# A change to a kernel

A Trainium2 kernel in Tile for eight cores. Each change is traced through the code before it is run; then its result is given, and at the end why.

## The inputs

From the reference program:

~~~python
kernel_name = 'mk_cond_seq_d1_seqx_r4_ce6ba9'
~~~

The reference program's inputs, by name, type and shape, before any split over the cores:

~~~text
x: bfloat16 [8, 256, 256]
cond_1024: bfloat16 [8, 256]
L0_cond_w_qkv: bfloat16 [256, 768]
L0_cond_b_qkv: bfloat16 [768]
L0_cond_w_proj: bfloat16 [256, 256]
L0_cond_b_proj: bfloat16 [256]
L0_cond_w_ada: bfloat16 [256, 1536]
L0_cond_b_ada: bfloat16 [1536]
L0_cond_w1: bfloat16 [256, 1024]
L0_cond_b1: bfloat16 [1024]
L0_cond_w2: bfloat16 [1024, 256]
L0_cond_b2: bfloat16 [256]
~~~

## The kernel

This version passes the check below.

~~~python
from contextlib import ExitStack
import concourse.bass as bass
from concourse import mybir
from concourse.kernels.custom_comms.operand import get_peer_info
from concourse.libnrt import PhysicalAddress
from concourse.masks import make_identity
F32 = mybir.dt.float32
BF16 = mybir.dt.bfloat16
ALU = mybir.AluOpType
ACT = mybir.ActivationFunctionType
AX = mybir.AxisListType
def input_shard_spec():
    return {
        "x": (("core_a", "core_b", "hbm"), None, None),
        "cond_1024": (("core_a", "core_b", "hbm"), None),
    }
def kernel(tc, ins, outs):
    nc = tc.nc
    x = ins["x"]
    cond = ins["cond_1024"]
    w_qkv, b_qkv = ins["L0_cond_w_qkv"], ins["L0_cond_b_qkv"]
    w_proj, b_proj = ins["L0_cond_w_proj"], ins["L0_cond_b_proj"]
    w_ada, b_ada = ins["L0_cond_w_ada"], ins["L0_cond_b_ada"]
    w1, b1 = ins["L0_cond_w1"], ins["L0_cond_b1"]
    w2, b2 = ins["L0_cond_w2"], ins["L0_cond_b2"]
    out = outs[0]
    EPS = 1e-6
    C, H, D, FF = 256, 16, 16, 1024
    mm = nc.tensor.matmul
    with (
        tc.sbuf_pool(name="const", bufs=1) as cp,
        tc.sbuf_pool(name="work", bufs=1) as wp,
        tc.sbuf_pool(name="pt", bufs=8) as ptp,
        tc.psum_pool(name="ps_s", bufs=3) as psS,
        tc.psum_pool(name="ps_m", bufs=1) as psM,
        tc.manual_schedule(),
        ExitStack() as stack,
    ):
        xt = cp.tile([128, 2, C], BF16, name="xt")
        ct = cp.tile([128, 2], BF16, name="ct")
        wa = [cp.tile([128, 2, n], BF16, name=f"wa{i}") for i, n in enumerate((512, 256, 512, 256))]
        wa_off = (0, 512, 768, 1280)
        wq = cp.tile([128, 2, 768], BF16, name="wq")
        wpr = cp.tile([128, 2, C], BF16, name="wpr")
        w1t = cp.tile([128, 2, FF], BF16, name="w1t")
        w2t = cp.tile([128, 8, C], BF16, name="w2t")
        ba = cp.tile([128, 128], BF16, name="ba")
        bq = cp.tile([128, 128], BF16, name="bq")
        b1t = cp.tile([128, 128], BF16, name="b1t")
        bp = cp.tile([128, C], BF16, name="bp")
        b2t = cp.tile([128, C], BF16, name="b2t")
        ones = cp.tile([128, 128], BF16, name="ones")
        zer = cp.tile([128, 512], BF16, name="zer")
        ident = cp.tile([128, 128], BF16, name="ident")
        mhalf = cp.tile([128, 2], F32, name="mhalf")
        pmask = cp.tile([128, 2], F32, name="pmask")
        vaug = wp.tile([128, 2, H, D + 1], BF16, name="vaug")
        st = [wp.tile([128, 9], F32, name=f"st{i}") for i in range(4)]
        tp0 = psS.tile([128, 2, 512], F32, name="tp0", tag="s")
        k0 = psS.tile([128, 2, 512], F32, name="k0", tag="s")
        tp1 = psS.tile([128, 2, 512], F32, name="tp1", tag="s")
        pm = [psM.tile([128, 512], F32, name=f"pm{i}") for i in range(2)]
        wada_v = w_ada.rearrange("(p j) n -> p j n", j=2)
        def load_wa(i):
            nc.sync.dma_start(out=wa[i][:], in_=wada_v[:, :, wa_off[i] : wa_off[i] + wa[i].shape[2]])
        def row(ap):
            return ap.rearrange("(o n) -> o n", o=1)
        def rows(ap):
            return ap.rearrange("(c p) -> c p", p=128)
        def pick(c, n=128):
            return ident[:, c : c + 1].broadcast_to([128, n])
        res = [wp.tile([128, C], BF16, name=f"resb{j}") for j in range(2)]
        every = [wp.tile([128, 8, C], BF16, name=f"every{j}") for j in range(2)]
        out_v = out.rearrange("b (p j) c -> p j b c", j=2)
        BODY = (mybir.EngineType.PE, mybir.EngineType.Activation, mybir.EngineType.DVE, mybir.EngineType.Pool)
        ENGINES = (mybir.EngineType.Pool, mybir.EngineType.SP)
        NARM = 256
        def send(j):
            for arm in tc.SwitchCoreId(ENGINES, n=NARM):
                rank = arm.logical % 8
                chip = [PhysicalAddress(arm.pa.node_id, arm.pa.rid, pnc) for pnc in range(8)]
                root = next(pa for pa in chip if pa.to_logical() % 8 == 0)
                masks = {pa.to_logical() % 8: get_peer_info(pa, root).peer_dma_mask for pa in chip}
                if j == 0 and rank == 0:
                    coll.wait_entry_barrier(synchronizes=[])
                if rank == 0:
                    nc.sync.dma_start(out=out_v[:, j, 0, :], in_=res[j][:])
                    coll.wait_inc(coll.sems[j], sum(masks[r].bit_count() for r in range(1, 8)), acquire=[every[j][:, 1:, :]])
                    nc.sync.dma_start(out=out_v[:, j, 1:, :], in_=every[j][:, 1:, :])
                else:
                    coll.remote_dma(
                        every[j][:, rank, :],
                        res[j][:],
                        remote_sem=coll.sems[j],
                        pid=root.pnc,
                        routing_id=root.rid,
                        dma_engine_mask=masks[rank],
                    )
        nc.vector.memzero(bq[:])
        nc.vector.memzero(ba[:])
        nc.sync.dma_start(out=xt[:], in_=x[0].rearrange("(p j) c -> p j c", j=2))
        nc.scalar.dma_start(out=ct[:], in_=cond[0].rearrange("(p j) -> p j", j=2))
        load_wa(0)
        nc.sync.dma_start(out=wq[:], in_=w_qkv.rearrange("(k p) n -> p k n", p=128))
        nc.vector.memzero(zer[:])
        nc.gpsimd.dma_start(out=ba[0:12, :], in_=rows(b_ada))
        nc.gpsimd.dma_start(out=bq[0:6, :], in_=rows(b_qkv))
        make_identity(nc, ident[:])
        nc.vector.memset(mhalf[:], -0.5)
        for i in range(4):
            nc.vector.memset(st[i][:, 6:8], 0.0)
            nc.vector.memset(st[i][:, 8:9], C * EPS)
        nc.vector.memset(ones[:], 1.0)
        nc.vector.memzero(bp[:])
        nc.vector.memzero(b1t[:])
        nc.vector.memzero(b2t[:])
        nc.vector.memset(vaug[:, :, :, D : D + 1], 1.0)
        for i in (2, 1, 3):
            load_wa(i)
        nc.sync.dma_start(out=wpr[:], in_=w_proj.rearrange("(k p) n -> p k n", p=128))
        nc.sync.dma_start(out=bp[0:1, :], in_=row(b_proj))
        nc.sync.dma_start(out=w2t[:], in_=w2.rearrange("(k p) n -> p k n", p=128))
        nc.sync.dma_start(out=b2t[0:1, :], in_=row(b2))
        nc.sync.dma_start(out=b1t[0:8, :], in_=rows(b1))
        nc.sync.dma_start(out=w1t[:], in_=w1.rearrange("(k p) n -> p k n", p=128))
        def dummy(n, ps):
            for _ in range(n):
                mm(ps, zer[:, 0:128], zer[:], start=True, stop=True)
        dummy(7, pm[1][:])
        touched = {}
        def bank(tile, b, inst):
            for o in touched.get((tile, 1 - b), ()):
                if o.ins.engine == inst.ins.engine:
                    continue
                tc.declare_no_dep(inst.ins, o.ins, reason="other PSUM bank of the tile")
            touched.setdefault((tile, b), []).append(inst)
            return inst
        coll = stack.enter_context(tc.collective(replica_groups=[list(range(8))], shared_outs=[every[0][:], every[1][:]], sems=2))
        en = wp.tile([128, 2], F32, name="en")
        sc = wp.tile([128, 2], BF16, name="sc")
        mv1 = wp.tile([128, 2, 2], F32, name="mv1")
        rs1 = wp.tile([128, 2], F32, name="rs1")
        xc = wp.tile([128, 2, C], BF16, name="xc")
        nc.scalar.activation(en[:], ct[:], ACT.Exp, scale=-1.0)
        for j in range(2):
            nc.vector.bn_stats(st[j][:, 0:6], xt[:, j, :])
        nc.vector.tensor_scalar(en[:], en[:], 1.0, None, ALU.add)
        for j in range(2):
            nc.vector.bn_aggr(mv1[:, j, :], st[j][:])
        nc.vector.reciprocal(en[:], en[:])
        nc.gpsimd.tensor_tensor(rs1[:], mv1[:, :, 1], mhalf[:], ALU.pow)
        nc.vector.tensor_tensor(sc[:], ct[:], en[:], ALU.mult)
        for j in range(2):
            nc.vector.tensor_scalar(xc[:, j, :], xt[:, j, :], mv1[:, j, 0:1], None, ALU.subtract)
        idv = ident[:].rearrange("p (s e d) -> p s e d", s=4, e=2)
        for e in range(2):
            nc.vector.tensor_reduce(pmask[:, e : e + 1], idv[:, :, e, :], AX.XY, ALU.add)
        def mod_mm(i, c0, ps, main):
            if not main:
                mm(ps, ba[:], ident[:, c0 : c0 + 4], start=True, stop=False, skip_group_check=True)
                return
            for col in range(4):
                for j in range(2):
                    mm(ps[:, col : col + 1], wa[i][:, j, col * 128 : (col + 1) * 128], sc[:, j : j + 1], start=False, stop=(j == 1), skip_group_check=True)
        def mod_evac(ps, name):
            m = wp.tile([128, 4], F32, name=name)
            nc.vector.tensor_copy(m[:, 0:2], ps[:, 0:2])
            nc.vector.tensor_scalar(m[:, 2:4], ps[:, 2:4], 1.0, None, ALU.add)
            return m
        def gate_mm(i, c0, ps, first):
            for b in range(2):
                mm(ps[:, b * 128 : (b + 1) * 128], pick(c0 + b), ba[:], start=(first and b == 0), stop=False, skip_group_check=True)
            for j in range(2):
                mm(ps, sc[:, j : j + 1].broadcast_to([128, 128]), wa[i][:, j, :], start=False, stop=(j == 1), skip_group_check=True)
        q0 = [pm[0][:, 0:128], tp1[:, 0, 128:256]]
        k1, q1 = pm[1][:, 0:256], pm[1][:, 256:512]
        def acc(ps, lhs, rhs, stop):
            return mm(ps, lhs, rhs, start=False, stop=stop, skip_group_check=True)
        def preset(ps, t, n, start):
            return mm(ps, bq[:], pick(t, n), start=start, stop=False, skip_group_check=True)
        mod_mm(0, 0, pm[1][:, 0:4], False)
        mod_mm(0, 0, pm[1][:, 0:4], True)
        for kc in range(2):
            bank("k0", kc, preset(k0[:, kc, 0:128], 2, 128, True))
        preset(q0[0], 0, 128, True)
        diag = wp.tile([128, 2, 128], BF16, name="diag")
        hT = wp.tile([128, 2, 256], BF16, name="hT")
        for j, tp in enumerate((tp0, tp1)):
            if j == 1:
                mod1 = mod_evac(pm[1][:, 0:4], "mod1")
            nc.vector.tensor_scalar(diag[:, j, :], ident[:], rs1[:, j : j + 1], None, ALU.mult)
            for cc in range(2):
                bank(f"tp{j}", cc, mm(tp[:, cc, 0:128], xc[:, j, cc * 128 : (cc + 1) * 128], diag[:, j, :], start=True, stop=True))
        for j, tp in enumerate((tp0, tp1)):
            js = slice(j * 128, (j + 1) * 128)
            bank(f"tp{j}", 0, nc.vector.tensor_scalar(hT[:, 0, js], tp[:, 0, 0:128], mod1[:, 2:3], mod1[:, 0:1], ALU.mult, ALU.add))
            bank(f"tp{j}", 1, nc.scalar.activation(hT[:, 1, js], tp[:, 1, 0:128], ACT.Identity, bias=mod1[:, 1:2], scale=mod1[:, 3:4]))
        preset(k1, 3, 256, True)
        preset(q1, 1, 256, False)
        qT = wp.tile([128, 2, 256], BF16, name="qT")
        kTm = wp.tile([128, 2, 2, 256], BF16, name="kTm")
        def w_k(t, k):
            return wq[:, k, 256 + t * 128 : 384 + t * 128]
        def w_q(t, k):
            return wq[:, k, t * 128 : (t + 1) * 128]
        for j in range(2):
            js = slice(j * 128, (j + 1) * 128)
            if j == 1:
                bank("tp1", 0, preset(q0[1], 0, 128, True))
            for k in range(2):
                bank("k0", j, acc(k0[:, j, 0:128], w_k(0, k), hT[:, k, js], k == 1))
            for k in range(2):
                m = acc(q0[j], w_q(0, k), hT[:, k, js], k == 1)
                if j == 1:
                    bank("tp1", 0, m)
        for k in range(2):
            acc(k1, w_k(1, k), hT[:, k, :], k == 1)
        for k in range(2):
            acc(q1, w_q(1, k), hT[:, k, :], k == 1)
        def k_evac(out, ps, n):
            return nc.vector.tensor_tensor(out, ps.unsqueeze(1).broadcast_to([128, 2, n]), pmask[:].unsqueeze(2).broadcast_to([128, 2, n]), ALU.mult)
        bank("k0", 0, k_evac(kTm[:, 0, :, 0:128], k0[:, 0, 0:128], 128))
        nc.scalar.copy(qT[:, 0, 0:128], q0[0])
        bank("k0", 1, k_evac(kTm[:, 0, :, 128:256], k0[:, 1, 0:128], 128))
        bank("tp1", 0, nc.vector.tensor_copy(qT[:, 0, 128:256], q0[1]))
        pts = {}
        def scores(j, t):
            ss = [psS.tile([128, 2, 2, 2, 128], F32, name="s", tag="s") for _ in range(2)]
            for kc in range(2):
                for e in range(2):
                    for a in range(4):
                        lo = 32 * a
                        mm(
                            ss[a // 2][:, a % 2, e, kc, :],
                            kTm[lo : lo + 32, t, e, kc * 128 : (kc + 1) * 128],
                            qT[lo : lo + 32, t, j * 128 : (j + 1) * 128],
                            start=True,
                            stop=True,
                            tile_position=(lo, 0),
                        )
            for half in range(2):
                pt = ptp.tile([128, 2, 2, 2, 128], BF16, name="pt")
                if (j, t, half) == (1, 1, 1):
                    for a in range(2):
                        nc.scalar.activation(pt[:, a], ss[half][:, a], ACT.Exp, scale=0.25)
                else:
                    nc.scalar.activation(pt[:], ss[half][:], ACT.Exp, scale=0.25)
                pts[(j, t, half)] = pt
        rz = wp.tile([128, 2, 2, 8, 1], F32, name="rz")
        attn = [wp.tile([128, 2, 8, D], BF16, name=f"attn{j}") for j in range(2)]
        attnT = [wp.tile([128, 2, 128], BF16, name=f"attnT{j}") for j in range(2)]
        def av_slot(j, t):
            return pm[(t + j) % 2][:, 0:136].rearrange("p (h d) -> p h d", h=8)
        def values(j, t, half):
            av = av_slot(j, t)
            pt = pts[(j, t, half)]
            for a in range(2):
                for e in range(2):
                    hh = 2 * (2 * half + a) + e
                    for kc in range(2):
                        mm(av[:, hh, :], pt[:, a, e, kc, :], vaug[:, kc, 8 * t + hh, :], start=(kc == 0), stop=(kc == 1))
        def recip(j, t):
            av = av_slot(j, t)
            nc.vector.reciprocal(rz[:, j, t], av[:, :, D : D + 1])
        def scale_av(j, t):
            av = av_slot(j, t)
            nc.vector.tensor_tensor(attn[j][:, t, :, :], av[:, :, 0:D], rz[:, j, t].broadcast_to([128, 8, D]), ALU.mult)
        def normalize(j, t):
            recip(j, t)
            scale_av(j, t)
        def attn_T(j, t, b):
            tpa = pm[b][:, 192:256].bitcast(BF16)
            nc.tensor.transpose(tpa, attn[j][:, t, :, :].rearrange("p h d -> p (h d)"), ident[:])
            nc.vector.tensor_copy(attnT[j][:, t, :], tpa)
        hT2 = [wp.tile([128, 2, 128], BF16, name=f"hT2{j}") for j in range(2)]
        ge = [wp.tile([128, 8, 128], BF16, name=f"ge{j}") for j in range(2)]
        diag2 = wp.tile([128, 2, 128], BF16, name="diag2")
        xc2 = wp.tile([128, 2, C], BF16, name="xc2")
        hps = {}
        def rstd(out, var):
            nc.gpsimd.tensor_tensor(out, var, mhalf[:, 0:1], ALU.pow)
        def hp_alloc(j):
            hps[j] = psS.tile([128, 8, 128], F32, name="hp", tag="s")
        def mlp1_bias(j, hf):
            cs = slice(4 * hf, 4 * hf + 4)
            pk = ident[:, cs].unsqueeze(2).broadcast_to([128, 4, 128])
            bank(f"hp{j}", hf, mm(hps[j][:, cs, :], b1t[:], pk, start=True, stop=False, skip_group_check=True))
        def mlp1(j, lo, hi):
            for k in range(2):
                for c in range(lo, hi):
                    bank(f"hp{j}", c // 4, mm(hps[j][:, c, :], w1t[:, k, c * 128 : (c + 1) * 128], hT2[j][:, k, :], start=False, stop=(k == 1), skip_group_check=True))
        def gelu(j, hf):
            bank(f"hp{j}", hf, nc.scalar.activation(ge[j][:, 4 * hf : 4 * hf + 4, :], hps[j][:, 4 * hf : 4 * hf + 4, :], ACT.Gelu_apprx_tanh))
        g12 = wp.tile([128, 2, C], F32, name="g12")
        g1, g2 = g12[:, 0, :], g12[:, 1, :]
        wpg = wp.tile([128, 2, C], BF16, name="wpg")
        bpg = wp.tile([128, C], BF16, name="bpg")
        w2g = wp.tile([128, 8, C], BF16, name="w2g")
        b2g = wp.tile([128, C], BF16, name="b2g")
        scores(0, 0)
        k_evac(kTm[:, 1], k1, 256)
        nc.vector.tensor_copy(qT[:, 1, :], q1)
        for kc in range(2):
            ps = pm[0][:, kc * 256 : (kc + 1) * 256]
            for b in range(2):
                mm(ps[:, b * 128 : (b + 1) * 128], pick(4 + b), bq[:], start=(kc == 0 and b == 0), stop=False, skip_group_check=True)
            for k in range(2):
                mm(ps, hT[:, k, kc * 128 : (kc + 1) * 128], wq[:, k, 512:768], start=False, stop=(k == 1), skip_group_check=True)
        nc.vector.tensor_copy(vaug[:, :, :, 0:D], pm[0][:].rearrange("p (k h d) -> p k h d", k=2, h=H))
        gate_mm(1, 4, pm[1][:, 0:256], True)
        nc.vector.tensor_copy(g1, pm[1][:, 0:256])
        nc.vector.tensor_tensor(bpg[:], bp[:], g1, ALU.mult)
        scores(0, 1)
        dummy(2, pm[0][:])
        gate_mm(3, 10, pm[1][:, 256:512], True)
        nc.vector.tensor_copy(g2, pm[1][:, 256:512])
        nc.vector.tensor_tensor(b2g[:], b2t[:], g2, ALU.mult)
        g1b, g2b = (g.unsqueeze(1).broadcast_to([128, 2, C]) for g in (g1, g2))
        def fold_w2(eng, q):
            eng.tensor_tensor(w2g[:, 2 * q : 2 * q + 2, :], w2t[:, 2 * q : 2 * q + 2, :], g2b, ALU.mult)
        nc.gpsimd.tensor_tensor(wpg[:], wpr[:], g1b, ALU.mult)
        for q in range(3):
            fold_w2(nc.gpsimd, q)
        mod_mm(2, 6, pm[0][:, 480:484], False)
        mod_mm(2, 6, pm[0][:, 480:484], True)
        values(0, 0, 0)
        values(0, 0, 1)
        normalize(0, 0)
        mod2 = mod_evac(pm[0][:, 480:484], "mod2")
        scores(1, 0)
        values(0, 1, 0)
        attn_T(0, 0, 0)
        values(0, 1, 1)
        normalize(0, 1)
        r0 = pm[0][:, 256:512]
        x1 = wp.tile([128, C], F32, name="x1")
        for t in range(2):
            mm(r0, attnT[0][:, t, :], wpg[:, t, :], start=(t == 0), stop=(t == 1), skip_group_check=True)
            if t == 0:
                mm(r0, ones[:], bpg[:], start=False, stop=False, skip_group_check=True)
                attn_T(0, 1, 1)
                scores(1, 1)
        nc.vector.tensor_tensor(x1[:], r0, xt[:, 0, :], ALU.add)
        ls0_mv = wp.tile([128, 2], F32, name="ls0_mv")
        ls0_rs = wp.tile([128, 1], F32, name="ls0_rs")
        values(1, 0, 0)
        values(1, 0, 1)
        recip(1, 0)
        nc.vector.bn_stats(st[2][:, 0:6], x1[:])
        scale_av(1, 0)
        nc.vector.bn_aggr(ls0_mv[:], st[2][:])
        rstd(ls0_rs[:], ls0_mv[:, 1:2])
        nc.vector.tensor_scalar(xc2[:, 0, :], x1[:], ls0_mv[:, 0:1], None, ALU.subtract)
        fin = psS.tile([128, 2, 512], F32, name="fin", tag="s")
        r1 = fin[:, 0, 0:256]
        m0 = fin[:, 1, 0:256]
        bank("fin", 0, mm(r1, ident[:], xt[:, 1, :], start=True, stop=False, skip_group_check=True))
        bank("fin", 0, mm(r1, ones[:], bpg[:], start=False, stop=False, skip_group_check=True))
        dummy(1, pm[0][:])
        hp_alloc(0)
        mlp1_bias(0, 0)
        values(1, 1, 0)
        attn_T(1, 0, 1)
        mlp1_bias(0, 1)
        nc.vector.tensor_scalar(diag2[:, 0, :], ident[:], ls0_rs[:], None, ALU.mult)
        gwarm = wp.tile([128, 1], BF16, name="gwarm")
        nc.scalar.activation(gwarm[:], mhalf[:, 0:1], ACT.Gelu_apprx_tanh)
        values(1, 1, 1)
        bank("fin", 0, mm(r1, attnT[1][:, 0, :], wpg[:, 0, :], start=False, stop=False, skip_group_check=True))
        recip(1, 1)
        scale_av(1, 1)
        tq0 = [pm[1][:, 256:384], fin[:, 1, 256:384]]
        mm(tq0[0], xc2[:, 0, 0:128], diag2[:, 0, :], start=True, stop=True)
        bank("fin", 1, mm(tq0[1], xc2[:, 0, 128:256], diag2[:, 0, :], start=True, stop=True))
        def hT2_dve(j, src):
            return nc.vector.tensor_scalar(hT2[j][:, 0, :], src, mod2[:, 2:3], mod2[:, 0:1], ALU.mult, ALU.add)
        def hT2_act(j, src):
            return nc.scalar.activation(hT2[j][:, 1, :], src, ACT.Identity, bias=mod2[:, 1:2], scale=mod2[:, 3:4])
        bank("fin", 1, hT2_act(0, tq0[1]))
        rzf = rz[:].rearrange("p j t h o -> p (j t h o)")
        bad = wp.tile([128, 2, 32], BF16, name="bad")
        nbad = wp.tile([1, 1], mybir.dt.int32, name="nbad")
        nc.gpsimd.tensor_scalar(bad[:, 0, :], rzf, 2.0**-80, None, ALU.is_lt)
        nc.gpsimd.tensor_scalar(bad[:, 1, :], rzf, 2.0**40, None, ALU.is_gt)
        fold_w2(nc.gpsimd, 3)
        hT2_dve(0, tq0[0])
        hp_alloc(1)
        mlp1_bias(1, 0)
        attn_T(1, 1, 0)
        mlp1_bias(1, 1)
        mm(pm[1][0:1, 400:464], ones[:, 0:1], bad[:].rearrange("p b h -> p (b h)"), start=True, stop=True)
        nc.vector.tensor_reduce(nbad[:], pm[1][0:1, 400:464], AX.X, ALU.max)
        bank("fin", 0, mm(r1, attnT[1][:, 1, :], wpg[:, 1, :], start=False, stop=True, skip_group_check=True))
        def safe_attention():
            sm = wp.tile([128, 4, 256], F32, name="sm")
            pb = wp.tile([128, 4, 256], BF16, name="pb")
            pT = wp.tile([128, 8, 128], BF16, name="pT")
            mx = wp.tile([128, 4], F32, name="mx")
            sc4 = hps[0][:].rearrange("p (h x) q -> p h (x q)", h=4)
            for j in range(2):
                for t in range(2):
                    for half in range(2):
                        for a in range(2):
                            lo = 32 * (2 * half + a)
                            for e in range(2):
                                mm(
                                    sc4[:, 2 * a + e, :],
                                    qT[lo : lo + 32, t, j * 128 : (j + 1) * 128],
                                    kTm[lo : lo + 32, t, e, :],
                                    start=True,
                                    stop=True,
                                    tile_position=(lo, 0),
                                )
                        nc.vector.tensor_reduce(mx[:], sc4, AX.X, ALU.max)
                        nc.vector.tensor_tensor(sm[:], sc4, mx[:].unsqueeze(2).broadcast_to([128, 4, 256]), ALU.subtract)
                        nc.scalar.activation(pb[:], sm[:], ACT.Exp, scale=0.25)
                        tpp = pm[0][:].bitcast(BF16).rearrange("p (h q) -> p h q", h=8)
                        for h in range(4):
                            for kc in range(2):
                                nc.tensor.transpose(tpp[:, 2 * h + kc, :], pb[:, h, kc * 128 : (kc + 1) * 128], ident[:])
                        nc.vector.tensor_copy(pT[:], tpp)
                        av = pm[1][:, 0:68].rearrange("p (h d) -> p h d", h=4)
                        for h in range(4):
                            for kc in range(2):
                                mm(av[:, h, :], pT[:, 2 * h + kc, :], vaug[:, kc, 8 * t + 4 * half + h, :], start=(kc == 0), stop=(kc == 1))
                        rq = rz[:, j, t, 4 * half : 4 * half + 4, :]
                        nc.vector.reciprocal(rq, av[:, :, D : D + 1])
                        nc.vector.tensor_tensor(attn[j][:, t, 4 * half : 4 * half + 4, :], av[:, :, 0:D], rq.broadcast_to([128, 4, D]), ALU.mult)
                    attn_T(j, t, t)
            r0 = pm[1][:, 256:512]
            mm(r0, ones[:], bpg[:], start=True, stop=False, skip_group_check=True)
            for t in range(2):
                mm(r0, attnT[0][:, t, :], wpg[:, t, :], start=False, stop=(t == 1), skip_group_check=True)
            nc.vector.tensor_tensor(x1[:], r0, xt[:, 0, :], ALU.add)
            nc.vector.bn_stats(st[2][:, 0:6], x1[:])
            nc.vector.bn_aggr(ls0_mv[:], st[2][:])
            rstd(ls0_rs[:], ls0_mv[:, 1:2])
            nc.vector.tensor_scalar(xc2[:, 0, :], x1[:], ls0_mv[:, 0:1], None, ALU.subtract)
            nc.vector.tensor_scalar(diag2[:, 0, :], ident[:], ls0_rs[:], None, ALU.mult)
            for cc in range(2):
                mm(pm[cc][:, 256:384], xc2[:, 0, cc * 128 : (cc + 1) * 128], diag2[:, 0, :], start=True, stop=True)
            hT2_dve(0, pm[0][:, 256:384])
            hT2_act(0, pm[1][:, 256:384])
            mlp1_bias(0, 0)
            mlp1_bias(0, 1)
            mlp1(0, 0, 4)
            mlp1(0, 4, 8)
            gelu(0, 0)
            gelu(0, 1)
            mlp2_bias(0, m0, True)
            mm(r1, ident[:], xt[:, 1, :], start=True, stop=False, skip_group_check=True)
            mm(r1, ones[:], bpg[:], start=False, stop=False, skip_group_check=True)
            for t in range(2):
                mm(r1, attnT[1][:, t, :], wpg[:, t, :], start=False, stop=(t == 1), skip_group_check=True)
            nc.vector.bn_stats(st[3][:, 0:6], r1)
            nc.vector.bn_aggr(ls1_mv[:], st[3][:])
            rstd(ls1_rs[:], ls1_mv[:, 1:2])
            nc.vector.tensor_scalar(xc2[:, 1, :], r1, ls1_mv[:, 0:1], None, ALU.subtract)
        def mlp2_bias(j, r, start):
            bank("fin", 1 - j, mm(r, ones[:], b2g[:], start=start, stop=False, skip_group_check=True))
        def mlp2(j, r, lo, hi):
            for c in range(lo, hi):
                bank("fin", 1 - j, mm(r, ge[j][:, c, :], w2g[:, c, :], start=False, stop=(c == 7), skip_group_check=True))
        ls1_mv = wp.tile([128, 2], F32, name="ls1_mv")
        ls1_rs = wp.tile([128, 1], F32, name="ls1_rs")
        bank("fin", 0, nc.vector.bn_stats(st[3][:, 0:6], r1))
        nc.vector.bn_aggr(ls1_mv[:], st[3][:])
        rstd(ls1_rs[:], ls1_mv[:, 1:2])
        bank("fin", 0, nc.vector.tensor_scalar(xc2[:, 1, :], r1, ls1_mv[:, 0:1], None, ALU.subtract))
        mlp1(0, 0, 4)
        gelu(0, 0)
        mlp2_bias(0, m0, True)
        mlp1(0, 4, 8)
        gelu(0, 1)
        unsafe = nc.values_load(nbad[:], engines=BODY, min_val=0, max_val=128, skip_runtime_bounds_check_because="a sum of 128 zeros and ones")
        with tc.If(unsafe != 0, preferred_fallthrough_block=False, label="unsafe"):
            safe_attention()
        nc.vector.tensor_scalar(diag2[:, 1, :], ident[:], ls1_rs[:], None, ALU.mult)
        for cc in range(2):
            mm(pm[cc][:, 0:128], xc2[:, 1, cc * 128 : (cc + 1) * 128], diag2[:, 1, :], start=True, stop=True)
        mlp2(0, m0, 0, 5)
        hT2_dve(1, pm[0][:, 0:128])
        hT2_act(1, pm[1][:, 0:128])
        mlp1(1, 0, 4)
        gelu(1, 0)
        mlp1(1, 4, 8)
        mlp2(0, m0, 5, 8)
        bank("fin", 1, nc.vector.tensor_tensor(res[0][:], m0, x1[:], ALU.add))
        send(0)
        mlp2_bias(1, r1, False)
        gelu(1, 1)
        mlp2(1, r1, 0, 4)
        mlp2(1, r1, 4, 8)
        bank("fin", 0, nc.vector.tensor_copy(res[1][:], r1))
        send(1)
~~~

## The check

Each version is built for the chip and then run in the instruction-level simulator with its race detector on. The run must end, and the outputs must be finite and agree with the reference within bounds. A version can fail by a data race, a semaphore race, a deadlock, NaN or inf, wrong values, a read of memory that it has not written, or a refusal by the build. The simulator fills memory that was never written with NaN and refuses most reads of bytes that still belong to an earlier tile. Tile gives a tile its slot at its first write; tiles of one tag take their slots in the order in which the code first writes them, while other ready work may be reordered; a deadlock over slots is found when the kernel is built. The race detector takes semaphore waits and drains, with what follows from them, as order. Queue order serves between TensorE's matmuls and transposes, except in the row-tile case below; on another engine it does not order a compute instruction's write after an earlier compute instruction's read, whatever the distance. It also counts as data races, when nothing orders them, two engines on one PSUM bank and 32-partition quadrant, reads included; two matmuls from different row tiles of one tiling mode into one bank and quadrant; and two Pool instructions in which different Q7 cores both read or both write the same 16 partitions, the cores being counted from each operand's start partition. A wait on an engine's compute instruction covers its earlier compute instructions. Most reads of SBUF or PSUM bytes last written under another tensor's name are refused, padding included.

## Change 1, to the kernel above

~~~diff
--- before.py
+++ after.py
@@ -250,7 +250,7 @@
         attn = [wp.tile([128, 2, 8, D], BF16, name=f"attn{j}") for j in range(2)]
         attnT = [wp.tile([128, 2, 128], BF16, name=f"attnT{j}") for j in range(2)]
         def av_slot(j, t):
-            return pm[(t + j) % 2][:, 0:136].rearrange("p (h d) -> p h d", h=8)
+            return pm[max(j, t)][:, 0:136].rearrange("p (h d) -> p h d", h=8)
         def values(j, t, half):
             av = av_slot(j, t)
             pt = pts[(j, t, half)]
@@ -268,27 +268,34 @@
         def normalize(j, t):
             recip(j, t)
             scale_av(j, t)
-        def attn_T(j, t, b):
-            tpa = pm[b][:, 192:256].bitcast(BF16)
-            nc.tensor.transpose(tpa, attn[j][:, t, :, :].rearrange("p h d -> p (h d)"), ident[:])
-            nc.vector.tensor_copy(attnT[j][:, t, :], tpa)
+        def attn_T(j, t, slot, in_bank=lambda i: i):
+            tpa = slot.bitcast(BF16)
+            in_bank(nc.tensor.transpose(tpa, attn[j][:, t, :, :].rearrange("p h d -> p (h d)"), ident[:]))
+            in_bank(nc.vector.tensor_copy(attnT[j][:, t, :], tpa))
         hT2 = [wp.tile([128, 2, 128], BF16, name=f"hT2{j}") for j in range(2)]
         ge = [wp.tile([128, 8, 128], BF16, name=f"ge{j}") for j in range(2)]
         diag2 = wp.tile([128, 2, 128], BF16, name="diag2")
         xc2 = wp.tile([128, 2, C], BF16, name="xc2")
         hps = {}
-        def rstd(out, var):
-            nc.gpsimd.tensor_tensor(out, var, mhalf[:, 0:1], ALU.pow)
         def hp_alloc(j):
             hps[j] = psS.tile([128, 8, 128], F32, name="hp", tag="s")
         def mlp1_bias(j, hf):
             cs = slice(4 * hf, 4 * hf + 4)
             pk = ident[:, cs].unsqueeze(2).broadcast_to([128, 4, 128])
             bank(f"hp{j}", hf, mm(hps[j][:, cs, :], b1t[:], pk, start=True, stop=False, skip_group_check=True))
-        def mlp1(j, lo, hi):
-            for k in range(2):
+        def mlp1(j, lo, hi, ks=(0, 1)):
+            for k in ks:
                 for c in range(lo, hi):
-                    bank(f"hp{j}", c // 4, mm(hps[j][:, c, :], w1t[:, k, c * 128 : (c + 1) * 128], hT2[j][:, k, :], start=False, stop=(k == 1), skip_group_check=True))
+                    bank(f"hp{j}", c // 4, mm(hps[j][:, c, :], w1t[:, k, c * 128 : (c + 1) * 128], hT2[j][:, k, :], start=False, stop=(k == ks[-1]), skip_group_check=True))
+        def mlp2_bias(j, r):
+            i = mm(r, ones[:], b2g[:], start=False, stop=False, skip_group_check=True)
+            if j == 1:
+                bank("fin", 0, i)
+        def mlp2(j, r, lo, hi):
+            for c in range(lo, hi):
+                i = mm(r, ge[j][:, c, :], w2g[:, c, :], start=False, stop=(c == 7), skip_group_check=True)
+                if j == 1:
+                    bank("fin", 0, i)
         def gelu(j, hf):
             bank(f"hp{j}", hf, nc.scalar.activation(ge[j][:, 4 * hf : 4 * hf + 4, :], hps[j][:, 4 * hf : 4 * hf + 4, :], ACT.Gelu_apprx_tanh))
         g12 = wp.tile([128, 2, C], F32, name="g12")
@@ -329,68 +336,87 @@
         mod2 = mod_evac(pm[0][:, 480:484], "mod2")
         scores(1, 0)
         values(0, 1, 0)
-        attn_T(0, 0, 0)
+        attn_T(0, 0, pm[0][:, 192:256])
         values(0, 1, 1)
         normalize(0, 1)
         r0 = pm[0][:, 256:512]
-        x1 = wp.tile([128, C], F32, name="x1")
-        for t in range(2):
-            mm(r0, attnT[0][:, t, :], wpg[:, t, :], start=(t == 0), stop=(t == 1), skip_group_check=True)
-            if t == 0:
-                mm(r0, ones[:], bpg[:], start=False, stop=False, skip_group_check=True)
-                attn_T(0, 1, 1)
-                scores(1, 1)
-        nc.vector.tensor_tensor(x1[:], r0, xt[:, 0, :], ALU.add)
-        ls0_mv = wp.tile([128, 2], F32, name="ls0_mv")
-        ls0_rs = wp.tile([128, 1], F32, name="ls0_rs")
-        values(1, 0, 0)
-        values(1, 0, 1)
-        recip(1, 0)
-        nc.vector.bn_stats(st[2][:, 0:6], x1[:])
-        scale_av(1, 0)
-        nc.vector.bn_aggr(ls0_mv[:], st[2][:])
-        rstd(ls0_rs[:], ls0_mv[:, 1:2])
-        nc.vector.tensor_scalar(xc2[:, 0, :], x1[:], ls0_mv[:, 0:1], None, ALU.subtract)
-        fin = psS.tile([128, 2, 512], F32, name="fin", tag="s")
-        r1 = fin[:, 0, 0:256]
-        m0 = fin[:, 1, 0:256]
-        bank("fin", 0, mm(r1, ident[:], xt[:, 1, :], start=True, stop=False, skip_group_check=True))
-        bank("fin", 0, mm(r1, ones[:], bpg[:], start=False, stop=False, skip_group_check=True))
-        dummy(1, pm[0][:])
-        hp_alloc(0)
-        mlp1_bias(0, 0)
-        values(1, 1, 0)
-        attn_T(1, 0, 1)
-        mlp1_bias(0, 1)
-        nc.vector.tensor_scalar(diag2[:, 0, :], ident[:], ls0_rs[:], None, ALU.mult)
-        gwarm = wp.tile([128, 1], BF16, name="gwarm")
-        nc.scalar.activation(gwarm[:], mhalf[:, 0:1], ACT.Gelu_apprx_tanh)
-        values(1, 1, 1)
-        bank("fin", 0, mm(r1, attnT[1][:, 0, :], wpg[:, 0, :], start=False, stop=False, skip_group_check=True))
-        recip(1, 1)
-        scale_av(1, 1)
-        tq0 = [pm[1][:, 256:384], fin[:, 1, 256:384]]
-        mm(tq0[0], xc2[:, 0, 0:128], diag2[:, 0, :], start=True, stop=True)
-        bank("fin", 1, mm(tq0[1], xc2[:, 0, 128:256], diag2[:, 0, :], start=True, stop=True))
+        def residual(r, j, in_bank=lambda i: i):
+            in_bank(mm(r, ident[:], xt[:, j, :], start=True, stop=False, skip_group_check=True))
+            in_bank(mm(r, ones[:], bpg[:], start=False, stop=False, skip_group_check=True))
+        def proj(r, j, t, in_bank=lambda i: i):
+            in_bank(mm(r, attnT[j][:, t, :], wpg[:, t, :], start=False, stop=(t == 1), skip_group_check=True))
+        def in_fin(b):
+            return lambda i: bank("fin", b, i)
+        residual(r0, 0)
+        proj(r0, 0, 0)
+        attn_T(0, 1, pm[1][:, 192:256])
+        scores(1, 1)
+        proj(r0, 0, 1)
+        ls_mv = [wp.tile([128, 2], F32, name=f"ls{j}_mv") for j in range(2)]
+        ls_rs = [wp.tile([128, 1], F32, name=f"ls{j}_rs") for j in range(2)]
+        def stats(j, r):
+            return nc.vector.bn_stats(st[2 + j][:, 0:6], r)
+        def mean_var(j):
+            nc.vector.bn_aggr(ls_mv[j][:], st[2 + j][:])
+        def rstd(j):
+            nc.gpsimd.tensor_tensor(ls_rs[j][:], ls_mv[j][:, 1:2], mhalf[:, 0:1], ALU.pow)
+        def center(j, r):
+            return nc.vector.tensor_scalar(xc2[:, j, :], r, ls_mv[j][:, 0:1], None, ALU.subtract)
+        def diag_std(j):
+            nc.vector.tensor_scalar(diag2[:, j, :], ident[:], ls_rs[j][:], None, ALU.mult)
+        def ln2_T(j, cc, ps):
+            return mm(ps, xc2[:, j, cc * 128 : (cc + 1) * 128], diag2[:, j, :], start=True, stop=True)
         def hT2_dve(j, src):
             return nc.vector.tensor_scalar(hT2[j][:, 0, :], src, mod2[:, 2:3], mod2[:, 0:1], ALU.mult, ALU.add)
         def hT2_act(j, src):
             return nc.scalar.activation(hT2[j][:, 1, :], src, ACT.Identity, bias=mod2[:, 1:2], scale=mod2[:, 3:4])
-        bank("fin", 1, hT2_act(0, tq0[1]))
+        values(1, 0, 0)
+        values(1, 0, 1)
+        stats(0, r0)
+        recip(1, 0)
+        mean_var(0)
+        rstd(0)
+        scale_av(1, 0)
+        center(0, r0)
+        fin = psS.tile([128, 2, 512], F32, name="fin", tag="s")
+        r1 = fin[:, 0, 0:256]
+        residual(r1, 1, in_fin(0))
+        in_fin(1)(mm(fin[:, 1, :], zer[:, 0:128], zer[:], start=True, stop=True))
+        hp_alloc(0)
+        mlp1_bias(0, 0)
+        values(1, 1, 0)
+        diag_std(0)
+        attn_T(1, 0, fin[:, 1, 384:448], in_fin(1))
+        tq0 = [fin[:, 1, 0:128], hps[0][:, 4, :]]
+        in_fin(1)(ln2_T(0, 0, tq0[0]))
+        bank("hp0", 1, ln2_T(0, 1, tq0[1]))
+        bank("hp0", 1, hT2_act(0, tq0[1]))
+        gwarm = wp.tile([128, 1], BF16, name="gwarm")
+        nc.scalar.activation(gwarm[:], mhalf[:, 0:1], ACT.Gelu_apprx_tanh)
+        values(1, 1, 1)
+        recip(1, 1)
+        scale_av(1, 1)
+        in_fin(1)(hT2_dve(0, tq0[0]))
+        proj(r1, 1, 0, in_fin(0))
+        hp_alloc(1)
+        mlp1_bias(1, 0)
+        mlp1_bias(0, 1)
         rzf = rz[:].rearrange("p j t h o -> p (j t h o)")
         bad = wp.tile([128, 2, 32], BF16, name="bad")
         nbad = wp.tile([1, 1], mybir.dt.int32, name="nbad")
         nc.gpsimd.tensor_scalar(bad[:, 0, :], rzf, 2.0**-80, None, ALU.is_lt)
         nc.gpsimd.tensor_scalar(bad[:, 1, :], rzf, 2.0**40, None, ALU.is_gt)
         fold_w2(nc.gpsimd, 3)
-        hT2_dve(0, tq0[0])
-        hp_alloc(1)
-        mlp1_bias(1, 0)
-        attn_T(1, 1, 0)
-        mlp1_bias(1, 1)
+        attn_T(1, 1, fin[:, 1, 448:512], in_fin(1))
+        mlp1(0, 0, 4, (1,))
         mm(pm[1][0:1, 400:464], ones[:, 0:1], bad[:].rearrange("p b h -> p (b h)"), start=True, stop=True)
         nc.vector.tensor_reduce(nbad[:], pm[1][0:1, 400:464], AX.X, ALU.max)
-        bank("fin", 0, mm(r1, attnT[1][:, 1, :], wpg[:, 1, :], start=False, stop=True, skip_group_check=True))
+        proj(r1, 1, 1, in_fin(0))
+        mlp1(0, 0, 4, (0,))
+        gelu(0, 0)
+        mlp1(0, 4, 8, (1, 0))
+        gelu(0, 1)
+        mlp2_bias(0, r0)
         def safe_attention():
             sm = wp.tile([128, 4, 256], F32, name="sm")
             pb = wp.tile([128, 4, 256], BF16, name="pb")
@@ -414,7 +440,7 @@
                         nc.vector.tensor_reduce(mx[:], sc4, AX.X, ALU.max)
                         nc.vector.tensor_tensor(sm[:], sc4, mx[:].unsqueeze(2).broadcast_to([128, 4, 256]), ALU.subtract)
                         nc.scalar.activation(pb[:], sm[:], ACT.Exp, scale=0.25)
-                        tpp = pm[0][:].bitcast(BF16).rearrange("p (h q) -> p h q", h=8)
+                        tpp = fin[:, 1, :].bitcast(BF16).rearrange("p (h q) -> p h q", h=8)
                         for h in range(4):
                             for kc in range(2):
                                 nc.tensor.transpose(tpp[:, 2 * h + kc, :], pb[:, h, kc * 128 : (kc + 1) * 128], ident[:])
@@ -426,70 +452,50 @@
                         rq = rz[:, j, t, 4 * half : 4 * half + 4, :]
                         nc.vector.reciprocal(rq, av[:, :, D : D + 1])
                         nc.vector.tensor_tensor(attn[j][:, t, 4 * half : 4 * half + 4, :], av[:, :, 0:D], rq.broadcast_to([128, 4, D]), ALU.mult)
-                    attn_T(j, t, t)
-            r0 = pm[1][:, 256:512]
-            mm(r0, ones[:], bpg[:], start=True, stop=False, skip_group_check=True)
-            for t in range(2):
-                mm(r0, attnT[0][:, t, :], wpg[:, t, :], start=False, stop=(t == 1), skip_group_check=True)
-            nc.vector.tensor_tensor(x1[:], r0, xt[:, 0, :], ALU.add)
-            nc.vector.bn_stats(st[2][:, 0:6], x1[:])
-            nc.vector.bn_aggr(ls0_mv[:], st[2][:])
-            rstd(ls0_rs[:], ls0_mv[:, 1:2])
-            nc.vector.tensor_scalar(xc2[:, 0, :], x1[:], ls0_mv[:, 0:1], None, ALU.subtract)
-            nc.vector.tensor_scalar(diag2[:, 0, :], ident[:], ls0_rs[:], None, ALU.mult)
+                    attn_T(j, t, pm[1][:, 192:256])
+            for j, r in enumerate((r0, r1)):
+                residual(r, j)
+                for t in range(2):
+                    proj(r, j, t)
+                stats(j, r)
+                mean_var(j)
+            rstd(0)
+            center(0, r0)
+            diag_std(0)
+            tq = [pm[1][:, 256:384], fin[:, 1, 256:384]]
             for cc in range(2):
-                mm(pm[cc][:, 256:384], xc2[:, 0, cc * 128 : (cc + 1) * 128], diag2[:, 0, :], start=True, stop=True)
-            hT2_dve(0, pm[0][:, 256:384])
-            hT2_act(0, pm[1][:, 256:384])
-            mlp1_bias(0, 0)
-            mlp1_bias(0, 1)
-            mlp1(0, 0, 4)
-            mlp1(0, 4, 8)
-            gelu(0, 0)
-            gelu(0, 1)
-            mlp2_bias(0, m0, True)
-            mm(r1, ident[:], xt[:, 1, :], start=True, stop=False, skip_group_check=True)
-            mm(r1, ones[:], bpg[:], start=False, stop=False, skip_group_check=True)
-            for t in range(2):
-                mm(r1, attnT[1][:, t, :], wpg[:, t, :], start=False, stop=(t == 1), skip_group_check=True)
-            nc.vector.bn_stats(st[3][:, 0:6], r1)
-            nc.vector.bn_aggr(ls1_mv[:], st[3][:])
-            rstd(ls1_rs[:], ls1_mv[:, 1:2])
-            nc.vector.tensor_scalar(xc2[:, 1, :], r1, ls1_mv[:, 0:1], None, ALU.subtract)
-        def mlp2_bias(j, r, start):
-            bank("fin", 1 - j, mm(r, ones[:], b2g[:], start=start, stop=False, skip_group_check=True))
-        def mlp2(j, r, lo, hi):
-            for c in range(lo, hi):
-                bank("fin", 1 - j, mm(r, ge[j][:, c, :], w2g[:, c, :], start=False, stop=(c == 7), skip_group_check=True))
-        ls1_mv = wp.tile([128, 2], F32, name="ls1_mv")
-        ls1_rs = wp.tile([128, 1], F32, name="ls1_rs")
-        bank("fin", 0, nc.vector.bn_stats(st[3][:, 0:6], r1))
-        nc.vector.bn_aggr(ls1_mv[:], st[3][:])
-        rstd(ls1_rs[:], ls1_mv[:, 1:2])
-        bank("fin", 0, nc.vector.tensor_scalar(xc2[:, 1, :], r1, ls1_mv[:, 0:1], None, ALU.subtract))
-        mlp1(0, 0, 4)
-        gelu(0, 0)
-        mlp2_bias(0, m0, True)
-        mlp1(0, 4, 8)
-        gelu(0, 1)
+                ln2_T(0, cc, tq[cc])
+            hT2_dve(0, tq[0])
+            hT2_act(0, tq[1])
+            for hf in range(2):
+                mlp1_bias(0, hf)
+                mlp1(0, 4 * hf, 4 * hf + 4)
+                gelu(0, hf)
+            mlp2_bias(0, r0)
+        in_fin(0)(stats(1, r1))
+        mean_var(1)
         unsafe = nc.values_load(nbad[:], engines=BODY, min_val=0, max_val=128, skip_runtime_bounds_check_because="a sum of 128 zeros and ones")
         with tc.If(unsafe != 0, preferred_fallthrough_block=False, label="unsafe"):
             safe_attention()
-        nc.vector.tensor_scalar(diag2[:, 1, :], ident[:], ls1_rs[:], None, ALU.mult)
-        for cc in range(2):
-            mm(pm[cc][:, 0:128], xc2[:, 1, cc * 128 : (cc + 1) * 128], diag2[:, 1, :], start=True, stop=True)
-        mlp2(0, m0, 0, 5)
-        hT2_dve(1, pm[0][:, 0:128])
-        hT2_act(1, pm[1][:, 0:128])
+        rstd(1)
+        in_fin(0)(center(1, r1))
+        diag_std(1)
+        tq1 = [pm[1][:, 0:128], fin[:, 1, 0:128]]
+        mlp2(0, r0, 0, 3)
+        ln2_T(1, 0, tq1[0])
+        in_fin(1)(ln2_T(1, 1, tq1[1]))
+        hT2_dve(1, tq1[0])
+        in_fin(1)(hT2_act(1, tq1[1]))
+        mlp2(0, r0, 3, 8)
+        mlp1_bias(1, 1)
+        nc.vector.tensor_copy(res[0][:], r0)
+        send(0)
         mlp1(1, 0, 4)
         gelu(1, 0)
         mlp1(1, 4, 8)
-        mlp2(0, m0, 5, 8)
-        bank("fin", 1, nc.vector.tensor_tensor(res[0][:], m0, x1[:], ALU.add))
-        send(0)
-        mlp2_bias(1, r1, False)
+        mlp2_bias(1, r1)
         gelu(1, 1)
         mlp2(1, r1, 0, 4)
         mlp2(1, r1, 4, 8)
-        bank("fin", 0, nc.vector.tensor_copy(res[1][:], r1))
+        in_fin(0)(nc.vector.tensor_copy(res[1][:], r1))
         send(1)
~~~

### Trace

1. Hunks in order.
 - `av_slot` becomes `pm[max(j, t)]`: slots (0,0) in pm0; (0,1), (1,0), (1,1) in pm1.
 - `attn_T` takes a PSUM slot and an `in_bank` wrapper, applied to the transpose and to the DVE copy into `attnT`.
 - `mlp1` gains `ks`; `mlp2_bias`/`mlp2` move up, with `bank("fin", 0, ...)` only for j=1.
 - `x1` goes away: the residual enters `r0 = pm[0][:, 256:512]` through `ident`, and r0 lives until `res[0]`.
 - `attn_T(1,0)`, `attn_T(1,1)` and `tq0[0]` go to bank 1 of `fin`; `tq0[1]` goes to bank 1 of `hps[0]`.
 - `safe_attention` uses `fin[:, 1, :]` for `tpp` and rebuilds r0 and r1.
 - The tail moves `rstd(1)` and `center(1, r1)` after the If, and `tq1` to pm1 and fin bank 1.

2. Does anything clear r0's bits while it accumulates? `residual(r0, 0)` opens with start=True over pm0's bank. Afterwards pm0 receives only `proj(r0,0,0)`, `proj(r0,0,1)`, `mlp2_bias(0, r0)` and `mlp2(0, r0, ...)`, all start=False. `values(1,1,*)` now lands in pm1, `dummy(1, pm[0][:])` is gone, and the safe path's `tpp` left pm0. The Trainium skill says a start=False matmul adds where the bit is set, so r0 = x + attention + MLP, and `tensor_copy(res[0][:], r0)` is the right value. The 0/1 identity passes bf16 `xt` exactly. In the safe branch, `residual(r0, 0)` restarts the bank, discarding the earlier `mlp2_bias`, and `mlp2_bias(0, r0)` is issued again. Closed.

3. pm1: `values(1,0,*)`, then `recip`/`scale_av(1,0)`, then `values(1,1,*)` at the same columns 0:136. Each head finishes kc=0 and kc=1 before the next start=True. No `declare_no_dep` names pm1, so the reads order the rewrite. `attn_T(0,1, pm[1][:, 192:256])` is evacuated without any accumulation open there. Closed.

4. hp0 bank 1: `ln2_T(0,1, hps[0][:,4,:])`, `hT2_act`, then `mlp1_bias(0, 1)` with start=True over chunks 4 to 7. These are registered in the same bank, so the bias waits for the ACT read. The start clears the stale bits and overwrites chunk 4. Values are sound.

5. The helper deserves care: `bank` calls `tc.declare_no_dep(inst.ins, o.ins, ...)` for each earlier instruction of another engine on the other bank. The arguments are two instructions, not a tile, so the whole edge between them goes, including any SBUF dependency the same pair carries. Question: does any new pair on opposite banks also share an SBUF tensor?

6. Pair A: `bank("hp0", 1, hT2_act(0, ...))` writes `hT2[0][:,1,:]`; `mlp1(0, 0, 4, (1,))` on hp0 bank 0 reads it, so the pair loses its edge. However, `mlp1_bias(0, 1)` stands earlier on PE and had to wait for that same ACT read on bank 1. A wait on PE before the reading matmul covers it. Closed.

7. Pair B: `attn_T(1, 0, fin[:, 1, 384:448], in_fin(1))` registers the DVE copy that writes `attnT[1][:,0,:]` under ("fin", 1). `proj(r1, 1, 0, in_fin(0))` reads that tensor and declares no dependency on the copy. In between, PE runs `in_fin(1)(ln2_T(0, 0, tq0[0]))`, which writes the same bank 1 that the copy reads; Tile serialises two engines on one bank. PE therefore waits for the copy first. Closed.

8. Pair C: `ln2_T(1, 1, tq1[1])` in fin bank 1 reads `xc2[:,1,:]`, written by `in_fin(0)(center(1, r1))`. The unbanked `ln2_T(1, 0, tq1[0])` precedes it, reads both `xc2` and `diag2[:,1,:]`, and waits for the later DVE `diag_std(1)`. Closed.

9. Pair D: `attn_T(1, 1, fin[:, 1, 448:512], in_fin(1))` registers the DVE copy writing `attnT[1][:,1,:]` under ("fin", 1). `proj(r1, 1, 1, in_fin(0))` is PE with lhs `attnT[1][:, 1, :]`, and `bank("fin", 0, ...)` drops its edge to that copy. What PE waits lie between?
 - `mlp1(0, 0, 4, (1,))` needs `w1t` and `hT2[0][:,1,:]` from ACT: no DVE instruction after the transpose.
 - `mm(pm[1][0:1, 400:464], ones, bad)` needs `bad` from Pool, which follows `recip(1,1)`, and pm1 free, whose last DVE reader is `scale_av(1, 1)`. Both precede the copy on DVE.
 - The DVE `tensor_reduce(nbad)` follows the copy, but PE does not wait on it before the projection.
 - The projection's output r1 in fin bank 0 has no earlier DVE access; `stats(1, r1)` comes later.
 So nothing printed makes PE wait for this copy.

10. Can the transpose itself serve as order? It runs on PE before the copy; the copy waits for PE, not the other way. The engines are independent and the Trainium skill makes a semaphore the only cross-engine order. The read of `attnT[1][:,1,:]` can thus meet the DVE write.

11. Does the passing code show what the dropped edge means? There `bank("tp1", 0, m)` reads `hT[:,1,128:256]` written by a banked ACT instruction, but `acc(k0[:, 1, ...], w_k(0, 1), hT[:, 1, js], ...)` precedes it and waits. Every such pair there is covered, so its pass fits a helper that drops the whole edge. It does not prove this: a `declare_no_dep` limited to the shared tile would keep the SBUF edge. The call names no tile.

12. Other places. In the safe branch `attn_T(j, t, pm[1][:, 192:256])` and `proj(r, j, t)` use the identity wrapper, so edges remain. Slots of tag "s" are first written in the order fin, hp0, hp1, each after score tiles whose Exp reads come earlier, so no cycle appears. `fin[:, 1, :]` is written by the zero matmul, and all reads are of freshly written columns. `mean_var(1)` is done on both paths before `rstd(1)`. The new operands are matmuls with SBUF inputs, and DVE instructions with one PSUM input; Pool touches only SBUF.

13. Arithmetic, banks and slots hold. The fault met first is pair D: an unordered DVE write and PE read of `attnT[1][:,1,:]` in SBUF, on every schedule if the declaration removes the pair's edge. Stale or unwritten values would be a consequence of the same race. The forecast is a data race, the remaining doubt being the reach of `declare_no_dep`.

Verdict before the run: it fails with a data race (chance of passing: 22 in 100).

### Result

The version failed with a data race.

~~~text
concourse.bass_interp.WorkerRaceCondition: Worker process crashed during simulation: 1 (exit code 1), 2 (exit code 1), 3 (exit code 1), 4 (exit code 1), 5 (exit code 1), 6 (exit code 1), 7 (exit code 1), 8 (exit code 1)
Worker 1 raised bass_rust.RaceCondition: Single-core race (core 0)
READ(attnT1_261) without proper synchronization with prior op WRITE(attnT1_261) which is DVE instruction #63, but this READ is only synchronized with DVE instructions through #62.
Prior Instruction I-516 : DVE TensorCopy wait:S[PE_88]>=210 out=[dt.bfloat16@attnT1_261_set+128:[[256, 128], [1, 128]]] in=[dt.bfloat16@fin_473_set+1920:[[2048, 128], [1, 128]]]  update:S[DVE_88]++1 layer=timed_kernel
Current Instruction I-1839 :  PE Ldweights in=[dt.bfloat16@attnT1_261_set+128:[[256, 128], [1, 128]]] tile_size=(128, 128) tile_position=(0, 0)  layer=timed_kernel
Prior Instruction Traceback:
File "kernel.py", line 410, in kernel
attn_T(1, 1, fin[:, 1, 448:512], in_fin(1))
File "kernel.py", line 274, in attn_T
in_bank(nc.vector.tensor_copy(attnT[j][:, t, :], tpa))
Current Instruction Traceback:
File "kernel.py", line 414, in kernel
proj(r1, 1, 1, in_fin(0))
File "kernel.py", line 347, in proj
in_bank(mm(r, attnT[j][:, t, :], wpg[:, t, :], start=False, stop=(t == 1), skip_group_check=True))
~~~

## Trying a fix

Step 9 found this fault as pair D. DVE instruction #63, I-516, is the copy into attnT1 from attn_T(1, 1), registered under ("fin", 1); I-1839 is the PE weight load of proj(r1, 1, 1, in_fin(0)), synchronized only through #62. The repair keeps that edge by leaving this projection unbanked.

~~~diff
--- before.py
+++ after.py
@@ -412,5 +412,5 @@
         mm(pm[1][0:1, 400:464], ones[:, 0:1], bad[:].rearrange("p b h -> p (b h)"), start=True, stop=True)
         nc.vector.tensor_reduce(nbad[:], pm[1][0:1, 400:464], AX.X, ALU.max)
-        proj(r1, 1, 1, in_fin(0))
+        proj(r1, 1, 1)
         mlp1(0, 0, 4, (0,))
         gelu(0, 0)
~~~

The default wrapper makes no declaration for this matmul, so its read of attnT[1][:, 1, :] waits for the DVE copy. The copy waits only for its transpose, already ahead on PE, so no cycle arises. Extra order against bank 1 of fin is harmless. Pairs A, B and C have other PE waits before their reads. The risk is a second fault in the tail or at the sends, which the early stop hid. Chance of passing: 87 in 100.

The patched version passed the check.

The pass confirms that the projection waits for the copy once it is left unbanked; the patched version was not run on a chip. The patch cures the fault and keeps the whole new layout. It gives up the declared independence from bank 1 of `fin` for this one matmul. Pairs A, B and C still lose their SBUF edges and rest on intervening PE waits, so moving those lines could expose them.

## Why change 1 failed

`bank` speaks of PSUM banks in its reason string, but `tc.declare_no_dep(inst.ins, o.ins, ...)` names two instructions, and the run shows their SBUF read-after-write gone too. Before the change `attn_T` was unbanked, which protected the same projection.

A chip would be exposed too: by the Trainium skill's architecture page engines run in parallel and meet only through semaphores, so stale `attnT` weights could be loaded (not run).

The trace in hindsight. The forecast was right. Step 9 decided it. The result settles the doubt in steps 11 and 13 over the reach of `declare_no_dep`: the SBUF edge goes with the PSUM one.

Steps 6, 7 and 8 close similar pairs through an intervening PE wait. The reads of steps 6 and 7 stand earlier in the PE queue than the read reported; that of step 8 stands later, so the first run did not test it. The patched version leaves all three pairs as they were and passed, which bears those steps out. Step 11's account of the passing kernel's `hT` pair fits the result.

To carry over. When an instruction is newly passed to a helper that drops the dependency between two instructions, check every tensor the pair shares, SBUF included. Where one of the two writes bytes that the other reads or writes, find another wait that orders them, or do not drop the dependency.
